# A change to a kernel

A Trainium2 kernel in Tile. Each change is traced through the code before it is run; then its result is given, and at the end why.

## The inputs

From the reference program:

~~~python
kernel_name = 'mk_cond_seq_d2_seqx_r2_d6ee20'
~~~

The reference program's inputs, by name, type and shape:

~~~text
x: float32 [4, 1024, 512]
cond_1024: float32 [4, 512]
mask_BxSxSx11_ik0: int32 [4, 1024, 1024, 11]
L0_cond_W_self: float32 [512, 1024]
L0_cond_b_self: float32 [512]
L0_cond_w_bias: float32 [11]
L0_cond_b_bias: float32 []
L0_cond_Wq: float32 [2, 512, 512]
L0_cond_bq: float32 [2, 512]
L0_cond_Wk: float32 [2, 512, 512]
L0_cond_bk: float32 [2, 512]
L0_cond_Wout: float32 [2, 16, 32, 512]
L0_cond_bout: float32 [2, 512]
L1_cond_W_mod: float32 [512, 3072]
L1_cond_b_mod: float32 [3072]
L1_cond_W_qkv: float32 [512, 3072]
L1_cond_W_out: float32 [1024, 512]
L1_cond_b_out: float32 [512]
L1_cond_W1: float32 [512, 2048]
L1_cond_b1: float32 [2048]
L1_cond_W2: float32 [2048, 512]
L1_cond_b2: float32 [512]
~~~

## The kernel

This version passes the check below. Parts that the changes do not touch are left out, as marked.

~~~python
from contextlib import ExitStack
import numpy as np
import concourse.bacc as bacc
import concourse.bass as bass
import concourse.tile as tile
from concourse import mybir
from concourse._compat import with_exitstack
from concourse.bass_utils import run_bass_kernel_spmd
from concourse.masks import make_identity
F32 = mybir.dt.float32
I32 = mybir.dt.int32
AF = mybir.ActivationFunctionType
ALU = mybir.AluOpType
AX = mybir.AxisListType
PSUM = bass.MemoryType.PSUM
P = 128
S = 1024
F = 512
FC = F // P
NT = S // P
# ... lines 21 to 28 left out
NGRP = 4
# ... lines 30 to 58 left out
):
    nc = tc.nc
    B = cond.shape[0]
    NTA = B * NT
# ... lines 63 to 71 left out
    cst = ctx.enter_context(tc.tile_pool(name="cst", bufs=1))
# ... lines 73 to 83 left out
    mv2 = cst.tile([P, NTA, 2], F32, name="mv2")
# ... lines 85 to 88 left out
    def statistics(xt, mv, pool):
        st = pool.tile([P, 6], F32, name="st", tag="st", bufs=2)
        nc.vector.bn_stats(st, xt)
        nc.vector.bn_aggr(mv, st)
# ... lines 93 to 98 left out
    x1d = [tc.dram_tile([P, F], F32, name=f"x1d{i}") for i in range(NTA)]
# ... lines 100 to 102 left out
    x2d = [tc.dram_tile([P, F], F32, name=f"x2d{i}") for i in range(NTA)]
    with ExitStack() as gctx:
        KC0 = GH * 2 * NG // P
        HF = GH * NG
        gp = gctx.enter_context(tc.tile_pool(name="gp", bufs=1))
# ... lines 108 to 130 left out
        with ExitStack() as sctx:
            sp = sctx.enter_context(tc.tile_pool(name="sp", bufs=1))
            sps = sctx.enter_context(tc.tile_pool(name="sps", bufs=7, space=PSUM))
# ... lines 134 to 136 left out
            for b in range(B):
                nc.scalar.dma_start(vcq[b * NG : (b + 1) * NG, :F], x[b * S : b * S + NG, :])
# ... lines 139 to 156 left out
            for d in range(2):
                for k, src in enumerate((gwkT, gwq, gwoT)):
                    ws.append(sp.tile([P, FC, F], F32, name=f"w{d}", tag=f"w{len(ws)}"))
# ... lines 160 to 192 left out
            def through_self(h):
                w = (wx, wq_in)[h]
                for c in range(FC):
                    for k in range(FC):
                        nc.tensor.matmul(
# ... lines 198 to 202 left out
                            skip_group_check=True,
# ... lines 204 to 256 left out
            def values(d):
                po = sps.tile([P, F], F32, name="pvr", tag="s")
                for k in range(FC):
                    nc.tensor.matmul(
                        po[:KV],
# ... lines 262 to 267 left out
                nc.vector.tensor_tensor(v, po[:KV], gboB[:, d, :], ALU.add)
                nc.sync.dma_start(vrd[d], v)
            def spread_values(d):
                src = vrd[d].rearrange("(b m) f -> m b f", b=B)
                for h in range(GH):
                    q = (2 * h + d) * NG
                    cuts = [q, *range((q // P + 1) * P, q + NG, P), q + NG]
                    for a, z in zip(cuts, cuts[1:]):
                        k, p = divmod(a, P)
# ... lines 277 to 302 left out
            values(0)
# ... lines 304 to 306 left out
            values(1)
# ... lines 308 to 314 left out
        NORM = ((x1d, mv1, rs1, nm1, SH_A, SC_A), (x2d, mv2, rs2, nm2, SH_M, SC_M))
# ... lines 316 to 320 left out
        def norm_row(st, i, on_act=False):
            _, mv, rs, nm, _, _ = NORM[st]
            if on_act:
# ... lines 324 to 330 left out
        def norm_rows(st, k, on_act=False):
            for i in range(k * VB, (k + 1) * VB):
                norm_row(st, i, on_act)
        def norm_T(st, k, c, bank, on_act=True):
            sh, sc = NORM[st][4:]
            b = k * VB // NT
            if st == 1 and k > 0:
                hT[st, k] = hT[st, 0]
            elif c == 0:
                hT[st, k] = rp.tile([P, FC, VB * P], F32, name="hT", tag="hT", bufs=2)
            pt = bank("ptn")
            for n in range(VB):
                nc.tensor.transpose(
                    pt[:, n * P : (n + 1) * P], xl[st, k * VB + n][:, c * P : (c + 1) * P], ident
                )
            scale, shift = modT[:, sc + c, b : b + 1], modT[:, sh + c, b : b + 1]
            if on_act:
                nc.scalar.activation(hT[st, k][:, c, :], pt, AF.Identity, scale=scale, bias=shift)
            else:
                nc.vector.tensor_scalar(hT[st, k][:, c, :], pt, scale, shift, ALU.mult, ALU.add)
# ... lines 351 to 362 left out
        def mm_qk(b, gp, k, n, half, bank):
            held = (qT, kT)[k]
            if (b, gp) not in held:
                held[b, gp] = qp.tile([P, S], F32, name="qk"[k] + "T", tag="qk"[k] + "T", bufs=2)
            if half == 0:
                part["qk", k, n] = bank("pqk")
# ... lines 369 to 377 left out
            if half == 1:
                if k == 0:
                    nc.scalar.mul(qT[b, gp][:, n * F : (n + 1) * F], pt, float(D**-0.5))
                else:
                    o = kT[b, gp].rearrange("p (c m k) -> p m k c", c=4, m=NT)
                    nc.scalar.copy(o[:, n * 4 : n * 4 + 4], pt.rearrange("p (m k c) -> p m k c", c=4, k=32))
        HB = F // 2
        def sums_a(e, o, a11, a12, a21, a22):
            e.tensor_tensor(o[0], a21, a22, ALU.add)
            e.tensor_tensor(o[1], o[0], a11, ALU.subtract)
            e.tensor_tensor(a21, a11, a21, ALU.subtract)
            e.tensor_tensor(o[2], a12, o[1], ALU.subtract)
# ... lines 390 to 394 left out
        def sums_b(*args):
            for f in steps_b(*args):
                f()
        def seven(get, short, lhs, rhs, nk, room, done, nq=2, view=lambda t: t):
# ... lines 399 to 401 left out
            def product(t, which, fresh=False):
                for q in range(nq):
                    for k in range(nk):
                        nc.tensor.matmul(
                            t[:, q * width : (q + 1) * width],
                            lhsT=lhs(which, q, k),
                            rhs=rhs(which, q, k),
                            start=(fresh and q == 0 and k == 0),
                            stop=(k == nk - 1),
                            skip_group_check=True,
                        )
            def keep_c():
                s5.append(short())
# ... lines 415 to 447 left out
        ex, tx = {}, {}
        PIECE = {0: (0, 0), 1: (0, 1), 3: (1, 1), 6: (1, 0)}
        SUM_A, SUM_B = {4: 0, 5: 1, 2: 2}, {4: 0, 5: 1, 3: 2}
        def weight_sums(e, key, w, home):
            ex[key] = home()
            o = [ex[key][:, k * HB : (k + 1) * HB].rearrange("p (c f) -> p c f", c=2) for k in range(3)]
            sums_a(e, o, w[:, :2, 0, :], w[:, 2:, 0, :], w[:, :2, 1, :], w[:, 2:, 1, :])
        def of_weights(key, w, which, c):
            if which in SUM_A:
                at = SUM_A[which] * HB + c * P
                return ex[key][:, at : at + P]
            h, f = PIECE[which]
            return w[:, 2 * f + c, h, :]
        def home_ex():
            return xp.tile([P, 3 * HB], F32, name="ex", tag="ex", bufs=1)
# ... lines 463 to 470 left out
        def of_rows(b, which, c):
            if which in SUM_B:
                return tx[b][:, 2 * SUM_B[which] + c, :]
            f, r = {0: (0, 0), 1: (1, 0), 2: (1, 1), 6: (0, 1)}[which]
            return hT[0, 2 * b + r][:, 2 * f + c, :]
        hs, hx = {}, {}
        def mlp_rows():
# ... lines 478 to 481 left out
            sums_b(nc.gpsimd, o, h[:, :2, :HB], h[:, :2, HB:], h[:, 2:, :HB], h[:, 2:, HB:])
        def mlp_weights(e, i, home):
            weight_sums(e, i, w1g[i], home)
        def up_lhs(p):
            return lambda which, q, c: of_weights(2 * p + q, w1g[2 * p + q], which, c)
        def up_rhs(which, q, c):
            if which in SUM_B:
                return tx["mlp"][:, SUM_B[which], c * HB : (c + 1) * HB]
            f, r = {0: (0, 0), 1: (1, 0), 2: (1, 1), 6: (0, 1)}[which]
            return hT[1, 0][:, 2 * f + c, r * HB : (r + 1) * HB]
# ... lines 492 to 494 left out
        def gelu(p, i, j, t):
            o = hidden(p, i, j)
            for q in (1, 0):
                m = i * MC // 2 + 2 * p + q
                cols = slice(q * HB, (q + 1) * HB)
                nc.scalar.activation(o[:, cols], t[:, cols], AF.Gelu, bias=vecs[:, V_1 + m : V_1 + m + 1])
        def up_sums(p):
            h = [hs[p][:, 2 * k : 2 * k + 2, :] for k in range(4)]
            sums_a(nc.vector, [hx[p][:, k] for k in range(3)], *h)
        wp = gctx.enter_context(tc.tile_pool(name="wp", bufs=2, reuse_waits="tile"))
        ps = gctx.enter_context(tc.tile_pool(name="ps", bufs=1, space=PSUM))
# ... lines 506 to 511 left out
        def g_start(i):
            pfs[i] = ps.tile([P, F], F32, name="pf", tag="pf", bufs=2)
# ... lines 514 to 517 left out
            nc.vector.scalar_tensor_tensor(pfs[i], qrB[:, i // NT, :], nz, bsB, ALU.mult, ALU.add)
        def g_startscores(i):
            pas[i] = ps.tile([P, 2, F], F32, name="pa", tag="pa")
# ... lines 521 to 523 left out
            nc.scalar.copy(pas[i][:, :, :HF], qbB[:, i // NT, :].rearrange("p (n k) -> p n k", n=2))
        def g_self(i):
            for c in range(FC):
                nc.tensor.matmul(
                    pfs[i], lhsT=xT[i][:, c, :], rhs=wx[:, c, :], start=False, stop=(c == FC - 1),
                    skip_group_check=True,
# ... lines 530 to 534 left out
        def g_selfT(i):
            pt = ps.tile([P, FC, P], F32, name="pt2", tag="tr")
# ... lines 537 to 548 left out
            on, add, mul = (wp.tile([P, 2 * NG], F32, name=n, tag=n) for n in ("on", "add", "mul"))
# ... lines 550 to 555 left out
        def g_scores(i):
            b = i // NT
            for n in range(2):
                for c in range(FC):
                    nc.tensor.matmul(
# ... lines 561 to 565 left out
                        skip_group_check=True,
# ... lines 567 to 596 left out
        def g_weightsT(i):
            att_t[i] = wp.tile([P, KC0, P], F32, name="wT", tag="wT", bufs=1)
            w = wts.pop(i).rearrange("p h m -> p (h m)")
            pt = ps.tile([P, KC0, P], F32, name="pt3", tag="wt")
# ... lines 601 to 604 left out
        def g_startattend(i):
            pos[i] = ps.tile([P, F], F32, name="po", tag="po")
# ... lines 607 to 609 left out
        def g_attend(i):
            for k in range(KC0):
                at = k * 3 * GD
                nc.tensor.matmul(
                    pos[i][:, at : at + P],
                    lhsT=att_t[i][:, k, :],
                    rhs=vb[:, i // NT, k, :],
                    start=False,
                    stop=(k == KC0 - 1),
                    skip_group_check=True,
                )
            del att_t[i]
        def g_rows(i):
            nc.vector.scalar_tensor_tensor(xs[i], pos.pop(i), 0.0, xs[i], ALU.max, ALU.add)
            nc.sync.dma_start(x1d[i], xs[i])
        mods = {}
        CW = F // 2
        def g_modload(r):
            kind, half = divmod(r, 2)
# ... lines 629 to 645 left out
        def g_mod(r):
            kind, half = divmod(r, 2)
            pm = ps.tile([P, F], F32, name="pm", tag="tr")
# ... lines 649 to 668 left out
            pt = ps.tile([P, 2, 4, 32], F32, name="ptm", tag="tr")
# ... lines 670 to 681 left out
                f(i)
        def bank_l0(name):
            return ps.tile([P, F], F32, name=name, tag="tr")
        def bank_pf(name):
            return ps.tile([P, F], F32, name=name, tag="pf", bufs=2)
        todo = [(0, 0, k, n, half, bank_pf) for k in range(2) for n in range(2) for half in range(2)]
        def ahead(n):
            for _ in range(n):
                mm_qk(*todo.pop(0))
        for s in range(-4, NTA + 2):
            do(g_load, s + 4)
            if s >= -2:
                do(g_loadmask, s + 4)
            if s in (1, 7, 13, 23):
                g_modload(s // 6)
            do(g_scores, s)
            if s == NTA:
                ahead(4)
            do(g_weightsT, s - 1)
            do(g_soft1, s)
            do(g_startscores, s + 1)
            do(g_startattend, s - 1)
            do(g_soft2, s)
            do(g_mask2, s + 2)
            do(g_mask1, s + 3)
            do(g_soft3, s)
            do(g_self, s + 2)
            if s >= NTA - 2:
                ahead((2, 1, 1, 0)[s - NTA + 2])
            do(g_selfT, s + 1)
            do(g_soft4, s)
            if 0 <= s - 2 < NTA:
                statistics(xs.pop(s - 2), mv1[:, s - 2, :], wp)
            do(g_soft5, s)
            do(g_attend, s - 1)
            do(g_selfout, s + 2)
            do(g_rows, s - 1)
            do(g_start, s + 3)
            do(g_sum, s + 4)
            if s in (6, 12, 22, 29):
                g_mod((s - 5) // 6 - s // 29)
            if s == 12:
                rstd(rs1, mv1, nm1, 0, NT)
            if s in (14, 21):
                norm_load(0, s // 7 - 2)
            if 15 <= s - s // 22 * 7 <= 16:
                for i in range(2):
                    norm_row(0, s // 22 * VB + 2 * ((s - 15) % 7) + i)
            if s in (17, 18, 19, 20, 24, 25, 26, 27):
                norm_T(0, s // 24, (s - 17) % 7, bank_l0)
            if s in (28, 29, 30):
                row_sum(0, (0, 1, 3)[s - 28])
            if s == 31:
                weight_sums(nc.gpsimd, ("v", 0, 0), wv[0, 0], home_ex)
            if s == 25:
                load_qk(0, 0)
                load_v(0, 0)
                load_qk(0, 1)
    vp = ctx.enter_context(tc.tile_pool(name="vp", bufs=1, side="right", reuse_waits="tile"))
    octx = ctx.enter_context(ExitStack())
    op_ = octx.enter_context(tc.tile_pool(name="op", bufs=1, side="right", reuse_waits="tile"))
    pctx = ctx.enter_context(ExitStack())
# ... lines 744 to 750 stand in the diff
        GW = 2 * P
        U = 32
# ... lines 753 to 781 stand in the diff
                t = op_.tile([P, F], F32, name=f"gate{k}", tag=f"gate{k}")
                spread(k, b, t)
                got.append(t)
            gate[b] = got
        def short():
            return op_.tile([P, F], F32, name="s", tag="s", bufs=1)
        def qk_sums(b, gp):
            weight_sums(nc.gpsimd, ("qk", b, gp), wqk[b, gp], home_ex)
        def v_sums(b, g):
            weight_sums(nc.gpsimd, ("v", b, g), wv[b, g], home_ex)
        def keys_of(t):
            return t.rearrange("p (m k c) -> p m k c", c=4, k=32)
        def keys_at(b, gp, j):
            return kT[b, gp].rearrange("p (c m k) -> p m k c", c=4, m=NT)[:, 4 * j : 4 * j + 4]
        def qk_steps(b, gp):
            def room():
                return keys_at(b, gp, 1)
            def done(i, j, t):
                for k, held in enumerate((qT, kT)):
                    if (b, gp) not in held:
                        held[b, gp] = qp.tile([P, S], F32, name="qk"[k] + "T", tag="qk"[k] + "T", bufs=2)
                if i == 0:
                    nc.scalar.mul(qT[b, gp][:, j * F : (j + 1) * F], t, float(D**-0.5))
                elif j == 0:
                    nc.scalar.copy(keys_at(b, gp, 0), keys_of(t))
            return with_two(
                get=two_banks.get, short=short, nk=2, nq=1, room=room, done=done, view=keys_of,
                lhs=lambda which, q, c: of_weights(("qk", b, gp), wqk[b, gp], which, c),
                rhs=lambda which, q, c: of_rows(b, which, c),
            )
        def v_steps(b, g):
            def at(i, j):
                if (b, g) not in vt:
                    vt[b, g] = vp.tile([P, NT, GW], F32, name="v", tag="v", bufs=2)
                return vt[b, g][:, VB * j : VB * (j + 1), i * P : (i + 1) * P]
            def rows_of(t):
                return t.rearrange("p (n f) -> p n f", n=VB)
            def done(i, j, t):
                if (i, j) != (1, 1):
                    nc.scalar.copy(at(i, j), rows_of(t))
            return with_two(
                get=two_banks.get, short=short, nk=2, nq=VB, room=lambda: at(1, 1), done=done, view=rows_of,
                lhs=lambda which, n, c: of_rows(b, which, c)[:, n * P : (n + 1) * P],
# ... lines 825 to 831 stand in the diff
                for j in range(2):
                    nc.tensor.matmul(
                        po[j * D : (j + 1) * D, :],
                        lhsT=vt[b, g][:, m, p * P + j * D : p * P + (j + 1) * D],
                        rhs=w[:, j, :, m, :],
# ... lines 837 to 864 stand in the diff
                for j in range(2):
                    q = slice(j * D, (j + 1) * D)
                    nc.tensor.matmul(
                        sc[j][:, n * F : (n + 1) * F],
                        lhsT=qT[b, gp][q, t * P : (t + 1) * P],
                        rhs=kT[b, gp][q, n * F : (n + 1) * F],
                        start=True,
                        stop=True,
                    )
            return sc
        def largest(sc):
            mx = ap_.tile([P, 1], F32, name="mx", tag="mx", bufs=4)
# ... lines 877 to 883 stand in the diff
        def scaled(j, w, sm):
            nc.vector.reciprocal(sm, sm)
            if j == 0:
                nc.scalar.mul(w, w, sm)
            else:
                nc.gpsimd.tensor_scalar(w, w, sm, None, ALU.mult)
# ... lines 890 to 896 stand in the diff
            if at == QT - 1:
                flat = wd[j].rearrange("p m t q -> p (m t q)")
                for u in range(4):
                    nc.sync.dma_start(
                        wT[b, gp, k][:, j, u].rearrange("p m q -> p (m q)"), flat[U * u : U * (u + 1), :]
                    )
# ... lines 903 to 909 stand in the diff
            two = [ps.tile([P, S], F32, name="up", tag="sc", bufs=2) for _ in range(2)]
            return {n: two[k // 2][:, k % 2 * F : (k % 2 + 1) * F] for k, n in enumerate(("ma", "mb", "mc", "md"))}
# ... lines 912 to 918 stand in the diff
            for k, f in enumerate(steps):
                chain.append(len(fill))
                add(lo + k, hi + k, units * (1 if k == 3 else 2), 2, f)
        ORDER = (
            ("qk", 0, -5, -5), ("v", 0, -1, 0), ("qk", 1, 2, 3), ("qk", 2, 6, 11), ("v", 1, 9, 16), ("qk", 3, 14, 19),
            ("qk", 4, 22, 27), ("v", 2, 25, 31), ("qk", 5, 30, 35), ("qk", 6, 38, 42), ("v", 3, 40, 45), ("qk", 7, 46, 48),
        )
        ends = {"qk": [None, None], "v": []}
        behind = []
        for b in range(B):
            s0 = b * NP * NT
            for kind, n, lo, hi in ORDER:
                first = n < 2 if kind == "qk" else n == 0
                if b == 0 and first:
                    if (kind, n) == ("qk", 0):
                        ends[kind] = ends[kind][1:]
                        continue
                    lo, hi = (0, 0) if kind == "v" else (4, 4)
                units, load, sums, steps = (
                    (1, load_qk, qk_sums, qk_steps) if kind == "qk" else (1.05, load_v, v_sums, v_steps)
                )
                if b > 0 or not first:
                    old = ends[kind].pop(0)
                    if old is not None:
                        behind.append((len(fill), old, 1))
                    add(-1, -1, 0, 0, load, b, n)
                if chain:
                    behind.append((len(fill), chain[-2], 0))
                if (kind, b, n) != ("v", 0, 0):
                    add(-1, -1, 0, 4, sums, b, n)
                add_steps(s0 + lo, s0 + hi, units, steps(b, n))
                ends[kind].append(chain[-1])
            for gp in range(NP):
                g, p = divmod(gp, 2)
                at = s0 + gp * NT
                if gp == 0 and b > 0:
                    for h, (ld, rws, tr) in enumerate(
                        ((-18, (-15, -14, -14, -13), -12), (-10, (-9, -9, -8, -8), -7))
                    ):
                        add(at + ld, at + ld, 0, 0, norm_load, 0, 2 * b + h)
                        for n, rw in enumerate(rws):
                            add(at + rw, at + rw, 0, 4, norm_row, 0, (2 * b + h) * VB + n, True)
                        for c in range(FC):
                            add(at + tr + c // 2, at + tr + c // 2, 0.4, 3, norm_T, 0, 2 * b + h, c, bank_q)
                    for k in range(4):
                        add(at - 7 + k, at - 7 + k, 0, 4, row_sum, b, k)
# ... lines 965 to 987 stand in the diff
        for n in range(VB):
            add(NS - 15 + n, NS - 15 + n, 0, 4, norm_row, 1, n, True)
        for c in range(FC):
            add(NS - 11 + c // 2, NS - 11 + c // 2, 0.4, 3, norm_T, 1, 0, c, bank_q)
        def put_w1(i, t):
            w1g[i] = t
            for k in range(2):
                col = k * MLP // 2 + i * P
                nc.sync.dma_start(t[:, :, k, :], w1[:, col : col + P].rearrange("(c p) f -> p c f", p=P))
        def put_w1_rows():
            t = rp.tile([P, FC, VB * P], F32, name="w1h", tag="hT", bufs=2)
            for k in range(2):
                put_w1(3 + k, t[:, :, k * HB : (k + 1) * HB].rearrange("p c (k f) -> p c k f", k=2))
        for i in range(3):
            add(NS - 12 + i, NS - 12 + i, 0, 0, load_w1, i, "wqk" if i < 2 else "wv")
# ... lines 1003 to 1009 stand in the diff
            hs[0] = hs.get(0) or home_v()
            return hidden(0, 1, 1)
        def done0(i, j, t):
            hs[0] = hs.get(0) or home_v()
            if (i, j) != (1, 1):
                nc.scalar.copy(hidden(0, i, j), t)
        first_unit = with_two(
            get=two_banks.get, short=short, lhs=up_lhs(0), rhs=up_rhs, nk=2, room=room0, done=done0
# ... lines 1018 to 1026 stand in the diff
                u, n = used.get(where[k], (0, 0))
# ... lines 1028 to 1036 stand in the diff
            for s in range(-8, NS):
                new = {}
                for (n, was), (cost, at) in best.items():
                    load, banks = used.get(s, (0, 0))
                    for m in range(2):
                        extra = 0
                        if m > 0:
# ... lines 1044 to 1050 stand in the diff
                        c = cost + cost_of(load, banks) + extra
                        if (n + m, m) not in new or c < new[n + m, m][0]:
                            new[n + m, m] = c, (at, (s,) * m)
                best = new
            at = min((best[k] for k in best if k[0] == len(chain)), key=lambda v: v[0])[1]
            slots = []
            while at:
                at, part_ = at
                slots.append(part_)
            for k, s in zip(chain, [s for part_ in reversed(slots) for s in part_]):
                where[k] = s
        def order_others():
            used = load_of(range(len(fill)))
            moved = True
            while moved:
                moved = False
                for k, (lo, hi, units, _, _) in enumerate(fill):
                    if k in inside or units == 0:
                        continue
                    u, n = takes(k)
                    def gain(s):
                        a, c = used.get(s, (0, 0))
                        return cost_of(a + u, c + n) - cost_of(a, c)
                    used[where[k]] = used[where[k]][0] - u, used[where[k]][1] - n
                    to = min(range(lo, hi + 1), key=gain)
                    if gain(to) < gain(where[k]) - 1e-9:
                        where[k] = to
# ... lines 1078 to 1084 stand in the diff
        kinds = {}
        for k, f in enumerate(fill):
            if k not in inside and k not in {k for k, _, _ in behind}:
                kinds.setdefault((f[0], f[1], f[2], f[3]), []).append(k)
        for ks in kinds.values():
            for k, w in zip(ks, sorted(where[k] for k in ks)):
                where[k] = w
        def fill_of(s):
            return [k for k in range(len(fill)) if where[k] == s]
        def emit(a, b):
            for s in range(a, b):
# ... lines 1096 to 1102 stand in the diff
                if s in steps and s - 1 not in steps and sum(fill[k][2] for k in fill_of(s)) >= 3:
                    while later:
                        later.pop(0)()
        row_sum(0, 2)
        emit(-3, 0)
        before = None
        for s in range(NS + 1):
            if before is not None:
                turn(*before[0], 0)
            while later:
                later.pop(0)()
            if s < NS:
                b, r = divmod(s, NP * NT)
                gp, t = divmod(r, NT)
                sc = scores(b, gp, t)
                mx = [largest(sc[j]) for j in range(2)]
                ws = [weights(sc[j], mx[j]) for j in range(2)]
                now = ((b, gp, t), ws)
                scaled(0, *ws[0])
            if before is not None:
                turn(*before[0], 1)
            before = None
            if s < NS:
                scaled(1, *ws[1])
                for j in range(2):
                    wn[(*now[0], j)] = ws[j][0]
                before = now
            if s < NS:
                emit(s, s + 1)
        sc_banks = halves()
        late = []
        second = with_four(
            get=sc_banks.get, short=short, lhs=up_lhs(1), rhs=up_rhs, nk=2,
            room=None,
            done=lambda i, j, t: late.append((i, j, t)),
        )
        for k in (0, 1, 3):
            second[k]()
        emit(NS, NS + 1)
        put_w1(5, home_q("qT")().rearrange("p (c k f) -> p c k f", c=FC, k=2))
        second[2]()
        emit(NS + 1, NS + 2)
        for i in range(2):
            for j in range(2):
                gelu(0, i, j, hidden(0, i, j))
        second[4]()
        emit(NS + 2, NS + 3)
        for k in (5, 6):
            second[k]()
        emit(NS + 3, NS + 4)
        held = home_q("kT")()
        nc.gpsimd.tensor_copy(held[:, : 3 * HB], ex[3][:, : 3 * HB])
        ex[3] = held
        hs[1] = home_v()
        for i, j, t in late:
            gelu(1, i, j, t)
    with ExitStack() as mctx:
        mp = mctx.enter_context(tc.tile_pool(name="mp", bufs=1, reuse_waits="tile"))
        hs[2] = mp.tile([P, NT, HB], F32, name="hs2")
        hs[3] = mp.tile([P, NT, HB], F32, name="hs3")
        for i in (6, 7):
            put_w1(i, mp.tile([P, FC, 2, P], F32, name=f"w1_{i}"))
        for i in range(4, MC // 2):
            mlp_weights(nc.vector, i, lambda: mp.tile([P, 3 * HB], F32, name="ex", tag="ex", bufs=4))
        emit(NS + 4, NS + 24)
# ... lines 1168 to 1170 left out
        ps = mctx.enter_context(tc.tile_pool(name="ps3", bufs=1, space=PSUM))
# ... lines 1172 to 1174 left out
        w2x = [mp2.tile([P, 3, 4, HB], F32, name=f"w2x{k}") for k in range(2)]
        for p in range(4):
            hx[p] = mp2.tile([P, 3, 2, HB], F32, name=f"hx{p}")
        up_banks, dn_banks = (
            {n: ps.tile([P, F], F32, name=n + x) for n in ("ma", "mb", "mc", "md")} for x in "ud"
        )
        for banks in (up_banks, dn_banks):
            for n in ("mb", "md"):
                nc.tensor.matmul(banks[n], lhsT=ident, rhs=hT[1, 0][:, 0, :], start=True, stop=True)
        gate2, bias2 = (tx["mlp"][:, k, :] for k in (3, 4))
        def dn_lhs(which, t, c):
            p, q = divmod(c, 2)
            rows = slice(t * P, (t + 1) * P)
            at = {4: 0, 5: 1, 2: 2}.get(which)
            if at is not None:
                return hx[p][:, at, q, rows]
            return hs[p][:, 2 * {0: 0, 1: 1, 6: 2, 3: 3}[which] + q, rows]
        def dn_rhs(which, t, c):
            k, r = divmod(c, 4)
            at = {4: 0, 5: 1, 3: 2}.get(which)
            if at is not None:
                return w2x[k][:, at, r, :]
            h, f = {0: (0, 0), 1: (1, 0), 2: (1, 1), 6: (0, 1)}[which]
            return w2s[2 * h + k][:, r, f * HB : (f + 1) * HB]
        def new_bank(name):
            flip.append(0)
            return up_banks[("ma", "mc")[len(flip) % 2]]
        def short():
            return mp2.tile([P, F], F32, name="s", tag="s", bufs=2)
        flip = []
        rows2 = {}
        NB2 = NTA // VB
        for k in range(NB2):
            b = k * VB // NT
            nxt = k + 1
            if nxt < NB2:
                norm_load(1, nxt)
            for p in range(2 if k == 0 else 0, 4):
                steps = with_four(
                    get=up_banks.get, short=short, lhs=up_lhs(p), rhs=up_rhs, nk=2,
                    room=lambda: hidden(p, 1, 1), done=lambda i, j, t: gelu(p, i, j, t),
                )
                for n, f in enumerate(steps):
                    f()
                    if k == 0 and n == (4 if p == 2 else 2):
                        for j in ((0, 1) if p == 2 else (2,)):
                            up_sums(j)
                if k > 0:
                    up_sums(p)
                elif p == 3:
                    sums = []
                    for j in range(2):
                        o = [w2x[j][:, n] for n in range(3)]
                        q, r = w2s[j], w2s[2 + j]
                        sums.append(steps_b(nc.vector, o, q[:, :, :HB], q[:, :, HB:], r[:, :, :HB], r[:, :, HB:]))
                    for n, two in enumerate(zip(*sums)):
                        for f in two:
                            f()
                        if n == 0:
                            up_sums(p)
                if p == 1 and k == 1:
                    rstd(rs2, mv2, nm2, 3 * NT, NTA)
                if p == 2 and nxt < NB2:
                    norm_rows(1, nxt)
# ... lines 1239 to 1245 stand in the diff
                for n in range(VB):
                    i = k * VB + n
                    rows2[n] = rp.tile([P, F], F32, name="x2", tag="xl", bufs=VB)
                    nc.sync.dma_start(rows2[n], x2d[i])
                if nxt < NB2:
                    mlp_rows()
                for n in range(VB):
                    nc.gpsimd.tensor_tensor(rows2[n], rows2[n], bias2, ALU.add)
            def dn_done(i, j, t):
                y = t if (i, j) == (1, 1) else short()
                g = gate2[:, j * HB : (j + 1) * HB].unsqueeze(1).to_broadcast([P, 2, HB])
                nc.vector.tensor_tensor(
                    y.rearrange("p (t f) -> p t f", t=2), t.rearrange("p (t f) -> p t f", t=2), g, ALU.mult
                )
                for n in range(2):
                    o = rows2[2 * i + n][:, j * HB : (j + 1) * HB]
                    nc.vector.tensor_tensor(o, o, y[:, n * HB : (n + 1) * HB], ALU.add)
                    if (i, j) in ((0, 1), (1, 0)):
                        at = k * VB + 2 * i + n
                        nc.sync.dma_start(out[at * P : (at + 1) * P, :], rows2[2 * i + n])
            steps = with_four(
                get=dn_banks.get, short=short, lhs=dn_lhs, rhs=dn_rhs, nk=MC // 2, room=None, done=dn_done
            )
            for n, f in enumerate(steps):
                f()
                if n == 0:
                    between()
def kernel(
    x, cond_1024, mask_BxSxSx11_ik0,
    L0_cond_W_self, L0_cond_b_self, L0_cond_w_bias, L0_cond_b_bias,
    L0_cond_Wq, L0_cond_bq, L0_cond_Wk, L0_cond_bk, L0_cond_Wout, L0_cond_bout,
    L1_cond_W_mod, L1_cond_b_mod, L1_cond_W_qkv, L1_cond_W_out, L1_cond_b_out,
    L1_cond_W1, L1_cond_b1, L1_cond_W2, L1_cond_b2,
):
    x = np.asarray(x)
    nb, s, f = x.shape
    mask = np.asarray(mask_BxSxSx11_ik0)
    adj = np.stack([mask[:, :, :NG, :], mask[:, :NG].transpose(0, 2, 1, 3)])
    ins = {
        "x": x.reshape(nb * s, f),
        "xt": x.reshape(nb * s // P, P, f // P, P).transpose(0, 3, 2, 1),
        "cond": cond_1024,
        "adj": adj.reshape(2, nb * s, NG * NL),
        "w_selfT": np.asarray(L0_cond_W_self).T,
        "b_self": L0_cond_b_self,
        "w_bias": np.asarray(L0_cond_w_bias).reshape(1, NL),
        "b_bias": np.asarray(L0_cond_b_bias).reshape(1, 1),
        "gwq": L0_cond_Wq,
        "gbq": L0_cond_bq,
        "gwkT": np.asarray(L0_cond_Wk).transpose(0, 2, 1),
        "gbk": L0_cond_bk,
        "gwoT": np.asarray(L0_cond_Wout).reshape(2, f, f).transpose(0, 2, 1),
        "gbo": L0_cond_bout,
        "w_mod": L1_cond_W_mod,
        "b_mod": L1_cond_b_mod,
        "w_qkv": L1_cond_W_qkv,
        "w_out": L1_cond_W_out,
        "b_out": L1_cond_b_out,
        "w1": L1_cond_W1,
        "b1": L1_cond_b1,
        "w2": L1_cond_W2,
        "b2": L1_cond_b2,
    }
    nc = bacc.Bacc("TRN2", target_bir_lowering=False, num_devices=1)
    arrays, args = {}, []
    for name, a in ins.items():
        a = np.ascontiguousarray(a)
        arrays[f"in_{name}"] = a
        args.append(nc.dram_tensor(f"in_{name}", a.shape, mybir.dt.from_np(a.dtype), kind="ExternalInput").ap())
    args.append(nc.dram_tensor("out_0", (nb * s, f), F32, kind="ExternalOutput").ap())
# ... lines 1316 to 1319 left out
~~~

## The check

Each version is built for the chip and then run in the instruction-level simulator with its race detector on. The run must end, and the outputs must be finite and agree with the reference within bounds. A version can fail by a data race, a semaphore race, a deadlock, NaN or inf, wrong values, a read of memory that it has not written, or a refusal by the build. The simulator fills memory that was never written with NaN and refuses most reads of bytes that still belong to an earlier tile. Tile gives a tile its slot at its first write; tiles of one tag take their slots in the order in which the code first writes them, while other ready work may be reordered; a deadlock over slots is found when the kernel is built.

## Change 1, to the kernel above

~~~diff
--- before.py
+++ after.py
@@ -744,7 +744,6 @@
     ps = pctx.enter_context(tc.tile_pool(name="ps2", bufs=1, space=PSUM))
     with ExitStack() as actx:
         ap_ = actx.enter_context(tc.tile_pool(name="ap", bufs=1, reuse_waits="tile"))
-        MM = dict(tag="mm", bufs=2)
         q1, q2 = (ps.tile([P, F], F32, name=n, tag=n) for n in ("q1", "q2"))
         two_banks = {"ma": q2, "mb": q1, "mc": q1, "md": q2}
         NP = 2 * NGRP
@@ -753,29 +752,29 @@
         KC = S // P
         QB = 256
         QT = QB // P
+        WB = 3
         NB = S // QB
         wout, gate = {}, {}
         vt, oT, xr, wn, wd, wT = {}, {}, {}, {}, {}, {}
-        def bank(name):
-            return ps.tile([P, F], F32, name=name, **MM)
         turns = []
         def bank_q(name):
             turns.append(0)
             return (q1, q2)[len(turns) % 2]
         def load_out(b, g):
-            t = op_.tile([P, 2, F], F32, name="wout", tag="wout", bufs=1)
+            t = op_.tile([P, 2, F], F32, name="wout", tag="wout", bufs=2)
             nc.sync.dma_start(t, w_out[g * GW : (g + 1) * GW, :].rearrange("(c p) f -> p c f", p=P))
             wout[b, g] = t
         def gate_out(b, g):
             t = wout[b, g]
             for p in range(2):
                 nc.gpsimd.tensor_tensor(t[:, p, :], t[:, p, :], gate[b][0], ALU.mult)
-        def load_rows(b, n):
-            t = op_.tile([P, F], F32, name="xr", tag="xr", bufs=NT)
-            nc.sync.dma_start(t, x1d[b * NT + n])
-            xr[b, n] = t
-        def gate_rows(b, n):
-            nc.gpsimd.tensor_tensor(xr[b, n], xr[b, n], gate[b][1], ALU.add)
+        def load_rows(b, m):
+            t = op_.tile([P, 2, F], F32, name="xr", tag="xr", bufs=NT // 2)
+            for r in range(2):
+                nc.sync.dma_start(t[:, r, :], x1d[b * NT + 2 * m + r])
+            xr[b, m] = t
+        def gate_rows(b, m, r):
+            nc.gpsimd.tensor_tensor(xr[b, m][:, r, :], xr[b, m][:, r, :], gate[b][1], ALU.add)
         def gates_of(b):
             got = []
             for k in range(2):
@@ -825,7 +824,7 @@
                 rhs=lambda which, n, c: of_weights(("v", b, g), wv[b, g], which, c),
             )
         def attend(b, gp, k):
-            po = ps.tile([P, QB], F32, name="pav", **MM)
+            po = ps.tile([P, F], F32, name="pav", tag="pav")[:, :QB]
             g, p = divmod(gp, 2)
             w = wT[b, gp, k]
             for m in range(KC):
@@ -837,28 +836,69 @@
                         start=(m == 0),
                         stop=(m == KC - 1),
                     )
-            if k == 0:
-                oT[b, gp] = op_.tile([P, S], F32, name="oT", tag="oT", bufs=3)
+            u, i = divmod(k, 2)
+            if i == 0:
+                oT[b, gp, u] = op_.tile([P, F], F32, name="oT", tag="oT", bufs=6)
             nc.scalar.copy(
-                oT[b, gp][:, k * QB : (k + 1) * QB].rearrange("p (t u q) -> p u t q", t=QT, u=4),
+                oT[b, gp, u][:, i * QB : (i + 1) * QB].rearrange("p (t u q) -> p u t q", t=QT, u=4),
                 po.rearrange("p (u t q) -> p u t q", t=QT, u=4),
             )
         def project(b, g, n):
-            po = ps.tile([P, F], F32, name="pout", **MM)
+            name = ("pu", "pav")[n % 2]
+            po = ps.tile([P, F], F32, name=name, tag=name)
             for p in range(2):
                 nc.tensor.matmul(
                     po,
-                    lhsT=oT[b, 2 * g + p][:, n * P : (n + 1) * P],
+                    lhsT=oT[b, 2 * g + p, n // 4][:, n % 4 * P : (n % 4 + 1) * P],
                     rhs=wout[b, g][:, p, :],
                     start=(p == 0),
                     stop=(p == 1),
                 )
-            t = xr[b, n]
+            t = xr[b, n // 2][:, n % 2, :]
             nc.vector.tensor_tensor(t, po, t, ALU.add)
-            if g == NGRP - 1:
-                i = b * NT + n
-                statistics(t, mv2[:, i, :], op_)
-                nc.sync.dma_start(x2d[i], t)
+            rows_out(b, n)
+        def rows_out(b, n):
+            t, i = xr[b, n // 2][:, n % 2, :], b * NT + n
+            statistics(t, mv2[:, i, :], op_)
+            nc.sync.dma_start(x2d[i], t)
+        osum, wsum = {}, {}
+        PU = ((1, 1, (0, 0)), (0, 1, (0, 0)), (5, 0, (0, 1)), (6, 0, (1, 1)), (3, 0, (1, 0)), (4, 1, (1, 1)), (2, 0, (0, 1)))
+        def out_weights(b, g):
+            w = wout[b, g]
+            wsum[b, g] = op_.tile([P, 3 * HB], F32, name="wsum", tag="wsum", bufs=1)
+            o = [wsum[b, g][:, k * HB : (k + 1) * HB] for k in range(3)]
+            sums_b(nc.gpsimd, o, w[:, 0, :HB], w[:, 0, HB:], w[:, 1, :HB], w[:, 1, HB:])
+        def out_sums(b, g, u):
+            osum[b, g] = op_.tile([P, 3 * HB], F32, name="osum", tag="osum", bufs=1)
+            o = [osum[b, g][:, k * HB : (k + 1) * HB] for k in range(3)]
+            l, r = (oT[b, 2 * g + p, u] for p in range(2))
+            sums_a(nc.gpsimd, o, l[:, :QB], r[:, :QB], l[:, QB:], r[:, QB:])
+        pu = {}
+        def out_step(b, g, u, k):
+            which, fresh, (i, j) = PU[k]
+            if fresh:
+                pu[0] = ps.tile([P, F], F32, name="pu", tag="pu")
+            if which in SUM_A:
+                a = osum[b, g][:, SUM_A[which] * HB : (SUM_A[which] + 1) * HB]
+            else:
+                h, f = {0: (0, 0), 1: (0, 1), 3: (1, 1), 6: (1, 0)}[which]
+                a = oT[b, 2 * g + f, u][:, h * QB : (h + 1) * QB]
+            if which in SUM_B:
+                r = wsum[b, g][:, SUM_B[which] * HB : (SUM_B[which] + 1) * HB]
+            else:
+                f, h = {0: (0, 0), 1: (1, 0), 2: (1, 1), 6: (0, 1)}[which]
+                r = wout[b, g][:, f, h * HB : (h + 1) * HB]
+            for q in range(2):
+                nc.tensor.matmul(
+                    pu[0][:, q * HB : (q + 1) * HB],
+                    lhsT=a[:, q * P : (q + 1) * P],
+                    rhs=r,
+                    start=(bool(fresh) and q == 0),
+                    stop=True,
+                    skip_group_check=True,
+                )
+            o = xr[b, 2 * u + i][:, :, j * HB : (j + 1) * HB]
+            nc.vector.tensor_tensor(o, pu[0].rearrange("p (r f) -> p r f", r=2), o, ALU.add)
         def scores(b, gp, t):
             sc = [ps.tile([P, S], F32, name="psc", tag="sc", bufs=2) for _ in range(2)]
             for n in range(2):
@@ -877,7 +917,7 @@
             nc.vector.tensor_reduce(mx, sc, axis=AX.X, op=ALU.max, negate=True)
             return mx
         def weights(sc, mx):
-            w = ap_.tile([P, S], F32, name="w", tag="w", bufs=4)
+            w = ap_.tile([P, S], F32, name="w", tag="w", bufs=WB)
             sm = ap_.tile([P, 1], F32, name="sm", tag="sm", bufs=4)
             nc.scalar.activation(w, sc, AF.Exp, bias=mx, accum_out=sm)
             return w, sm
@@ -890,7 +930,7 @@
         def turn(b, gp, t, j):
             k, at = divmod(t, QT)
             if at == 0:
-                wd[j] = ap_.tile([P, 4 * KC, QT, U], F32, name="wd", tag=f"wd{j}", bufs=2)
+                wd[j] = ap_.tile([P, 4 * KC, QT, U], F32, name="wd", tag="wd", bufs=3)
                 if j == 0:
                     wT[b, gp, k] = ap_.tile([P, 2, 4, KC, QT * U], F32, name="wT", tag="wT", bufs=2)
             nc.vector.transpose(wd[j][:, :, at, :], wn.pop((b, gp, t, j)).rearrange("p (m k) -> p m k", k=U))
@@ -903,7 +943,7 @@
         def home_q(tag):
             return lambda: qp.tile([P, S], F32, name="ex", tag=tag, bufs=2)
         def home_o():
-            return op_.tile([P, S], F32, name="ex", tag="oT", bufs=3)
+            return op_.tile([P, 3 * HB], F32, name="ex", tag="wsum", bufs=1)
         def home_v():
             return vp.tile([P, NT, GW], F32, name="hs", tag="v", bufs=2)
         def halves():
@@ -912,7 +952,7 @@
         fill = []
         NS = B * NP * NT
         LAG = 4
-        chain = []
+        chain, outs = [], []
         def add(lo, hi, units, place, f, *args):
             fill.append((lo, hi, units, place, lambda: f(*args)))
         def add_steps(lo, hi, units, steps):
@@ -965,23 +1005,39 @@
                 for k in range(NB):
                     lo = at + QT * k + LAG
                     add(lo, lo + (lo < NS - 8), 2, 1, attend, b, gp, k)
-                if p == 1:
+                if p == 1 and at == NS - NT:
                     for n in range(NT):
-                        lo = at + max(QT * (n // 2) + LAG + 2 + (g == 0), 7)
-                        hi = at + 19
-                        if at == NS - NT:
-                            lo = hi = NS + (-2, -1, -1, 0, 1, 1, 3, 3)[n]
-                        add(lo, hi, 1, 2, project, b, g, n)
+                        lo = NS + (-2, -1, -1, 0, 1, 1, 3, 3)[n]
+                        add(lo, lo, 1, 2, project, b, g, n)
+                elif p == 1:
+                    if outs:
+                        behind.append((len(fill), outs[-1], 0))
+                        add(-1, -1, 0, 4, out_weights, b, g)
+                    else:
+                        add(at + 6, at + 6, 0, 4, out_weights, b, g)
+                    for u in range(2):
+                        for k in range(len(PU)):
+                            lo, hi = ((at + 8, at + 10), (at + 12, at + 17))[u]
+                            if k == 0:
+                                behind.append((len(fill), len(fill) + 1, 0))
+                                add(-1, -1, 0, 4, out_sums, b, g, u)
+                            outs.append(len(fill))
+                            add(lo + k, hi + k, 0.5, 2, out_step, b, g, u, k)
+                            if g == NGRP - 1 and k >= 5:
+                                for r in range(2):
+                                    behind.append((len(fill), outs[-1], 1))
+                                    add(-1, -1, 0, 4, rows_out, b, 4 * u + 2 * (6 - k) + r)
                 if gp == 0:
                     lo = max(at - 1, 0)
                     add(lo, lo, 0, 0, gates_of, b)
-                    for n in range(NT):
-                        lo = at + (1 + n if b == 0 else 14 + n // 2)
-                        add(lo, lo, 0, 0, load_rows, b, n)
-                        add(lo + 1, lo + 1, 0, 4, gate_rows, b, n)
+                    for m in range(NT // 2):
+                        lo = at + (1 + m if b == 0 else (9, 10, 17, 18)[m])
+                        add(lo, lo, 0, 0, load_rows, b, m)
+                        for r in range(2):
+                            add(lo + 2 + r, lo + 2 + r, 0, 4, gate_rows, b, m, r)
                 if p == 0:
-                    add(at + 12, at + 12, 0, 0, load_out, b, g)
-                    add(at + 13, at + 13, 0, 4, gate_out, b, g)
+                    add(at + 8, at + 8, 0, 0, load_out, b, g)
+                    add(at + 9, at + 9, 0, 4, gate_out, b, g)
         add(3, 3, 0, 4, rstd, rs1, mv1, nm1, NT, NTA)
         add(NS - 20, NS - 20, 0, 4, rstd, rs2, mv2, nm2, 0, 3 * NT)
         add(NS - 18, NS - 18, 0, 0, norm_load, 1, 0)
@@ -1003,7 +1059,7 @@
         add(NS - 7, NS - 7, 0, 0, put_w1_rows)
         add(NS - 8, NS - 8, 0, 4, mlp_rows)
         for i in range(4):
-            at = NS - (10, 9, 6, 4)[i]
+            at = NS - (10, 9, 6, 3)[i]
             home = (home_ex, home_q("qT"), home_q("kT"), home_o)[i]
             add(at, at, 0, 4, mlp_weights, nc.gpsimd, i, home)
         def room0():
@@ -1018,9 +1074,9 @@
         )
         add_steps(NS - 7, NS - 5, 1, first_unit)
         where = [f[0] for f in fill]
-        inside = set(chain)
+        inside = set(chain) | set(outs)
         def takes(k):
-            return fill[k][2], int(k not in inside and fill[k][3] in (1, 2))
+            return fill[k][2], int(fill[k][3] == 1)
         def load_of(ks):
             used = {}
             for k in ks:
@@ -1028,9 +1084,9 @@
                 used[where[k]] = u + takes(k)[0], n + takes(k)[1]
             return used
         def cost_of(u, n):
-            return u * u + 4 * max(n - 2, 0) ** 2
-        def order_chain():
-            used = load_of(k for k in range(len(fill)) if k not in inside)
+            return u * u + 4 * max(n - 1, 0) ** 2
+        def order_chain(chain, apart):
+            used = load_of(k for k in range(len(fill)) if k not in set(chain))
             values = {where[k] for k, f in enumerate(fill) if f[3] == 1}
             first_steps = set(range(0, len(chain), 4))
             best = {(0, 0): (0, ())}
@@ -1044,7 +1100,7 @@
                             if n == len(chain) or not fill[chain[n]][0] <= s <= fill[chain[n]][1]:
                                 break
                             load += fill[chain[n]][2]
-                            if was and n not in first_steps and s not in values:
+                            if apart and was and n not in first_steps and s not in values:
                                 extra = 3
                         if n + m < len(chain) and fill[chain[n + m]][1] <= s:
                             continue
@@ -1078,7 +1134,8 @@
                         moved = True
                     used[where[k]] = used.get(where[k], (0, 0))[0] + u, used.get(where[k], (0, 0))[1] + n
         for _ in range(4):
-            order_chain()
+            order_chain(chain, True)
+            order_chain(outs, False)
             order_others()
         for k, n, late in behind:
             where[k] = where[n] + late
@@ -1096,7 +1153,8 @@
                 steps = {where[k] for k in chain}
                 def place(k):
                     if k in inside:
-                        return 2.5 if s - 1 in steps else 0.5
+                        at = 2.5 if s - 1 in steps else 0.5
+                        return at if k in chain else min(at, 2) + 0.1 if s in steps else 2
                     return fill[k][3]
                 for k in sorted(fill_of(s), key=lambda k: (place(k), k)):
                     fill[k][4]()
@@ -1239,7 +1297,7 @@
             def between():
                 if nxt < NB2:
                     for c in range(FC):
-                        norm_T(1, nxt, c, new_bank, on_act=False)
+                        norm_T(1, nxt, c, new_bank, on_act=(k == 0 or c % 2 == 1))
                 if k * VB % NT == 0:
                     spread(2, b, gate2)
                     spread(3, b, bias2)
~~~

### Trace

1. Hunks in order.
 - The `MM` pair and `bank()` go. `WB = 3`.
 - `wout` goes to 2 slots. `xr` becomes four `[P,2,F]` tiles.
 - `attend` uses PSUM tag `pav`. `oT` becomes per-u `[P,F]`, 6 slots.
 - `project` alternates `pu`/`pav`.
 - New: `rows_out`, `out_weights` (`wsum`), `out_sums` (`osum`), `out_step` (`pu`).
 - `w` has 3 slots; `wd` is one tag with 3 slots. `home_o` moves to tag `wsum`.
 - Scheduling: `outs`, new row/weight load slots, `mlp_weights` 3 at NS-3, costs, two `order_chain` calls, `place`.
 - `norm_T` alternates engines between MLP blocks.

2. PSUM. q1, q2, `pu`, `pav` are one bank each, and `sc` is 2×4 KiB = 4 banks: 8 in all, as before. No printed line still uses `MM` or the removed `bank()`; `norm_T` receives `bank_q`.

3. SBUF. `op_` changes: wout +4 KiB, wsum +3, osum +3, xr 16→16, oT 12→12, so +10 KiB. `ap_`: w −4, wd 32→24 = −8. The net is −2 KiB in attention. Later `mp` (8+8+4+4+12 = 36 KiB) opens after `ap_` (about 68 KiB) has closed, so the 10 KiB has room there.

4. Is the seven-product algebra right? `sums_a` gives o0 = a21+a22, o1 = o0−a11, a21 := a11−a21, o2 = a12−o1. Products are 0 = A11B11, 1 = A12B21, 5 = o1·T2, 4 = o0·T1, 6 = S3·T3, 3 = A22·T4, 2 = o2·B22. The PU run adds:
 - P1, then P0, to (0,0);
 - P0+P5 to (0,1);
 - P0+P5+P6 to (1,1);
 - the same plus P3 to (1,0);
 - fresh P4 to (1,1);
 - P4+P2 to (0,1).
 These are the four Winograd outputs, given T4 = B21−T2. The body of `steps_b` is left out, so that sign is not visible. `SUM_B` and the (f,h) map match `up_rhs`.

5. Row mapping. `lhsT=a[:, q*P:(q+1)*P]` on half i of u gives row tile 4u+2i+q. The target `xr[b, 2u+i][:, q]` is loaded from x1d at 2(2u+i)+q, the same tile. `attend` k=2u+i fills oT columns i*QB. Both agree.

6. Written bits. A fresh step has start=True only at q=0, which clears the whole bank; q=1 finds clear bits and overwrites. The Trainium skill's PSUM page allows this for disjoint columns. Nonfresh steps accumulate on set bits. The Vector read between them is of the same tile, so it is tracked. In `attend`, j=0 and j=1 write partitions 0–63 and 64–127, different quadrants.

7. `out_sums` has place 4 in the slot of step k=0, so it is issued after that step. Does k=0 need osum? It is product 1: A12 and B21, both originals. `for m in range(2)` permits one step per slot, so k=2, the first osum reader, is at least two slots later. Product 0 reads A11, untouched. The in-place a21 is read at k=3, as S3. Closed.

8. Windows, with A the p=1 start: u=0 steps A+8+k..A+10+k, u=1 A+12+k..A+17+k. Fourteen single slots in A+8..A+23 are feasible. The next group starts at A+24. Inputs: attend k=1 of p=1 is at A+6 or A+7, k=3 at A+10 or A+11, both before use. wout is gated at A+1; `out_weights` runs at A+6, or at the previous last step (A+5..A+7), before A+8.

9. oT with 6 slots. First writes are near A−4, A, A+4, A+8, A+12, A+16, A+20. The last u=0 read is k=4, ≤A+14; the last u=1 read ≤A+21. At A+12 five are live, at A+20 five. wout with two slots: group g is loaded at 16g+8 and group g−2 ends by 16g−1. Enough.

10. xr across batches, with s0' the next start. u=0 rows_out end by s0'+9; the i=1 tile is free by s0'+8 for the load at s0'+9, and the next load is at +10. u=1 rows end by s0'+16; loads are at 17 and 18. Gating at 11–13 precedes the first step at s0'+16; m=2,3 are gated at 19–21 before the u=1 steps (≥23). `rows_out` after k=5 covers i=1 (complete) and after k=6 covers i=0 (complete).

11. `w` with 3 slots: `turn(...,0)` reads the earlier j=0 tile before new ones are written; live are old j=1 plus two new, 3. `wd` with 3 slots: the fourth tile waits only for the first pair's DMA, which is issued earlier in code. No circle.

12. Tail, batch 3, group 2, A = NS−24. u=1 k=5 lands in NS−4..NS−2 and k=6 in NS−3..NS−1. Loads there: attend and project put 3 at NS−2, so that slot is probably skipped, giving k=5 at NS−3 and k=6 at NS−1. `project(3,3,0)` at NS−2 then first-writes a new `pu` tile between k=5 and k=6. Does this deadlock? The old tile's slot waits for k=6's matmuls and add. These need osum, wout group 2, the old pu and xr m=2. project n=0 touches xr m=0 and its own tile. k=6 therefore depends on nothing behind project; ready work may pass it. Its data stay safe, because release needs all accessors.

13. The same test for wsum: the last `SUM_B` read is k=5; the MLP tile is first written at NS−3, place 4, after a k=5 placed at NS−3. At NS−2 the Pool sum would wait on PE work that is independent of it. `ex[3]` has 768 columns and exactly those are copied before `op_` can close. Projects n=4..7 come at NS+1 and later, after all xr m=2,3 additions.

14. `norm_T` with `on_act` uses the printed `activation` branch on a PSUM operand: legal. Pool operands in the new sums are all SBUF.

15. Weighing. No certain fault appears. The riskiest new access is k=6 on the old `pu` after project's first write of that tag; what closes it is `pu[0]` still naming the old tile, with no dependence on project. The remaining doubt is a slot deadlock at that point, then the hidden T4 sign. The forecast is a pass.

Verdict before the run: it passes the check (chance of passing: 77 in 100).

### Result

The version deadlocked.

~~~text
DeadlockException: Deadlock detected!
Tile pu_16382 (needed by I-16383, InstMatmult from kernel.py::850) is waiting for a slot of tag 'pu' (without tag= or offset=, a tile's tag is its name) of pool 'ps2' (bufs=1); all of that tag's slots are held by pu_16323.
If the tiles on a line above must be live at the same time, raise bufs= for their tag or give some of them another tag.
  line 1374, in kernel: with tile.TileContext(nc) as tc:
~~~

## Trying a fix

The tile line says that `pu_16382`, needed by matmul I-16383 at line 850, waits while `pu_16323` holds the only `pu` slot. Counted from the hunk headers, line 850 is the matmul of `project`. In the last batch `project(3,3,0)` is fixed at NS-2. The previous group's k=5 opens a `pu` tile that k=6 must still add to, and k=6 may be as late as NS-1. The tile numbers, 59 apart, fit k=5 at NS-3; that placement is likely, not printed. Step 12 saw this interleaving but let k=6 pass the waiting project. The message contradicts that conclusion; which edge holds k=6 back is not shown. The change's shared name `("pu", "pav")[n % 2]` sets it off. Project 0 needs another bank; `pav` is opened and emptied within each call. Projects 4 and 6 follow k=6.

~~~diff
--- before.py
+++ after.py
@@ -845,5 +845,5 @@
             )
         def project(b, g, n):
-            name = ("pu", "pav")[n % 2]
+            name = "pu" if n in (4, 6) else "pav"
             po = ps.tile([P, F], F32, name=name, tag=name)
             for p in range(2):
~~~

No `pu` tile is now opened between k=5 and k=6: projects 0 to 3 use `pav`, and 4 and 6 start at NS+1 or later, after k=6 at NS-1 at the latest. Each `pav` tile is complete and read within its own call, so one slot suffices. PSUM stays at eight banks. The remaining risks are an unseen dependency behind the message, a hidden `wsum` wait if k=5 is later than NS-3, and the unprinted sign of T4. Chance of passing: 77 in 100.

The patched version passed the check.

The pass bears out that `project` taking `pu` at NS-2 was the fault; the placement of k=5, read from a gap of 59 that also counts instructions of left-out lines, stays a guess. The patch cures the fault for the check; the patched version was not run on a chip. It gives up the alternation of banks for projects 0 to 3. Ending that group's u=1 window before NS-2 is another place to mend.

## Why change 1 failed

The slot rule comes from the check: a tile takes its slot at its first write, and tiles of one tag are first written in code order. With one slot, a tile's last use has to stand in the code before the next tile's first write, or the build has to be able to bring that use forward. Before the change, `attend` and `project` each opened a tile of the two-slot tag `mm` and emptied it in the same call, so no lifetime crossed a schedule slot. No printed data dependence of k=6 on `project` was found, so why the scheduler did not let k=6 pass is not shown.

On a chip. The build stops while the instructions are being ordered, so no program exists and nothing reaches a chip.

The trace in hindsight. Step 12 reached the exact place and dismissed it: "k=6 therefore depends on nothing behind project; ready work may pass it." It assumed that absence of a data dependence guarantees that the scheduler will issue k=6 past a matmul waiting for its only slot. The permission is for ready work, and the absence of a printed data dependence does not show that k=6 was ready here.

The ranges of step 12, NS−4..NS−2 for k=5 and NS−3..NS−1 for k=6, allow the crossing without forcing it. Step 15 named the same access as riskiest and closed it with `pu[0]` still naming the old tile, which settles the data but not the slot; it rightly kept a slot deadlock at that point as the remaining doubt.

To carry over. When work spread over schedule slots carries a tile of a one-slot tag from one step to the next, check from the window bounds and the tie-breaks that no other allocation of that tag can be emitted between them. Do not count on reordering to rescue an interleaving.
